# Ring-semaphore accounting on the Pool queue between the edge-row gathers and the rest of the destination prefetch

A Trainium2 kernel in raw Bass, reviewed for correctness before it was run.

## The reference

~~~python
import numpy as np
import jax
import jax.numpy as jnp
def _softmax(x, axis=-1):
    return jax.nn.softmax(x, axis=axis)
def _gelu(x):
    return jax.nn.gelu(x, approximate=True)
def _silu(x):
    return jax.nn.silu(x)
def _sigmoid(x):
    return jax.nn.sigmoid(x)
def _layernorm(x, axis=-1, eps=1e-05):
    m = jnp.mean(x, axis=axis, keepdims=True)
    v = jnp.var(x, axis=axis, keepdims=True)
    return (x - m) / jnp.sqrt(v + eps)
def _scatter_add(tgt, idx, src, axis=0):
    return tgt.at[idx].add(src)
def _segment_sum(src, seg, n):
    return jax.ops.segment_sum(src, seg, n)
kernel_name = 'mk_gnn_preln_d2_gnn_r64_608392'
def setup_inputs(seed: int=0):
    np.random.seed(seed)
    _w = jnp.asarray
    def _rec_inputs():
        import jax
        import jax.numpy as jnp
        _gk = jax.random.key(seed)
        x = -0.0005121 + 1.001 * jax.random.normal(jax.random.fold_in(_gk, 1), (100000, 64), jnp.float32)
        src = jax.random.randint(jax.random.fold_in(_gk, 2), (25000,), 0, 100000, jnp.int32)
        dst = jnp.minimum((100000 * jax.random.uniform(jax.random.fold_in(_gk, 3), (25000,)) ** 2.0).astype(jnp.int32), 99999)
        _o = jnp.argsort(dst, stable=True)
        src = src[_o]
        dst = dst[_o]
        edge_attr_3 = 0.000438201 + 0.99985 * jax.random.normal(jax.random.fold_in(_gk, 12), (25000, 3), jnp.float32)
        edge_weight = jax.random.uniform(jax.random.fold_in(_gk, 14), (25000,), jnp.float32, 0.0, 0.999999)
        return (x, src, dst, edge_attr_3, edge_weight)
    x, src, dst, edge_attr_3, edge_weight = _rec_inputs()
    def _L0_gnn_setup():
        import jax, jax.numpy as jnp
        import numpy as np
        N_NODES = 50000
        N_EDGES = 500000
        FEAT = 64
        HEADS = 4
        key = jax.random.key(seed)
        ks = jax.random.split(key, 8)
        x = jax.random.normal(ks[0], (N_NODES, FEAT), jnp.float32)
        edge_index = jax.random.randint(ks[1], (2, N_EDGES), 0, N_NODES)
        edge_vec = jax.random.normal(ks[2], (N_EDGES, 3), jnp.float32)
        edge_len = jax.random.uniform(ks[3], (N_EDGES,), jnp.float32)
        w_proj = jax.random.normal(ks[4], (HEADS, FEAT, FEAT), jnp.float32) / np.float32(np.sqrt(FEAT))
        xav = np.float32(np.sqrt(6.0 / (HEADS + FEAT)))
        radial_score = jax.random.uniform(ks[5], (HEADS, FEAT), jnp.float32, -xav, xav)
        tangential_score = jax.random.uniform(ks[6], (HEADS, FEAT), jnp.float32, -xav, xav)
        radial_distance_scale = jnp.array(1.0, jnp.float32)
        w_out = jax.random.normal(ks[7], (FEAT, FEAT), jnp.float32) / np.float32(np.sqrt(FEAT))
        return {'x': x, 'edge_index': edge_index, 'edge_vec': edge_vec, 'edge_len': edge_len, 'w_proj': w_proj, 'radial_score': radial_score, 'tangential_score': tangential_score, 'radial_distance_scale': radial_distance_scale, 'w_out': w_out}
    _L0_gnn_all = _L0_gnn_setup()
    _L0_gnn_in = {k: v for k, v in _L0_gnn_all.items() if k in ('w_proj', 'radial_score', 'tangential_score', 'radial_distance_scale', 'w_out')}
    del _L0_gnn_all
    def _L1_gnn_setup():
        import jax, jax.numpy as jnp
        import numpy as np
        N_NODES = 100000
        N_EDGES = 18750
        HID = 64
        N_LAYERS = 3
        GAMMA = -0.45
        ZETA = 1.05
        key = jax.random.key(seed)
        ks = jax.random.split(key, 8)
        s = 0.05
        return {'features': jax.random.normal(ks[0], (N_NODES, HID), jnp.float32), 'nb_W': jax.random.normal(ks[1], (N_LAYERS, HID, HID), jnp.float32) * s, 'nb_b': jnp.zeros((N_LAYERS, HID), jnp.float32), 'self_W': jax.random.normal(ks[2], (N_LAYERS, HID, HID), jnp.float32) * s, 'self_b': jnp.zeros((N_LAYERS, HID), jnp.float32), 'att1_W': jax.random.normal(ks[3], (N_LAYERS, 2 * HID, HID), jnp.float32) * s, 'att1_b': jnp.zeros((N_LAYERS, HID), jnp.float32), 'att2_W': jax.random.normal(ks[4], (N_LAYERS, HID, 1), jnp.float32) * s, 'att2_b': jnp.zeros((N_LAYERS, 1), jnp.float32), 'row': jax.random.randint(ks[5], (N_EDGES,), 0, N_NODES, jnp.int32), 'col': jax.random.randint(ks[6], (N_EDGES,), 0, N_NODES, jnp.int32)}
    _L1_gnn_all = _L1_gnn_setup()
    _L1_gnn_in = {k: v for k, v in _L1_gnn_all.items() if k in ('nb_W', 'nb_b', 'self_W', 'self_b', 'att1_W', 'att1_b', 'att2_W', 'att2_b')}
    del _L1_gnn_all
    return {'x': x, 'src': src, 'dst': dst, 'edge_attr_3': edge_attr_3, 'edge_weight': edge_weight, 'L0_gnn_w_proj': _L0_gnn_in['w_proj'], 'L0_gnn_radial_score': _L0_gnn_in['radial_score'], 'L0_gnn_tangential_score': _L0_gnn_in['tangential_score'], 'L0_gnn_radial_distance_scale': _L0_gnn_in['radial_distance_scale'], 'L0_gnn_w_out': _L0_gnn_in['w_out'], 'L1_gnn_nb_W': _L1_gnn_in['nb_W'], 'L1_gnn_nb_b': _L1_gnn_in['nb_b'], 'L1_gnn_self_W': _L1_gnn_in['self_W'], 'L1_gnn_self_b': _L1_gnn_in['self_b'], 'L1_gnn_att1_W': _L1_gnn_in['att1_W'], 'L1_gnn_att1_b': _L1_gnn_in['att1_b'], 'L1_gnn_att2_W': _L1_gnn_in['att2_W'], 'L1_gnn_att2_b': _L1_gnn_in['att2_b']}
def reference(x, src, dst, edge_attr_3, edge_weight, L0_gnn_w_proj, L0_gnn_radial_score, L0_gnn_tangential_score, L0_gnn_radial_distance_scale, L0_gnn_w_out, L1_gnn_nb_W, L1_gnn_nb_b, L1_gnn_self_W, L1_gnn_self_b, L1_gnn_att1_W, L1_gnn_att1_b, L1_gnn_att2_W, L1_gnn_att2_b):
    import jax
    import jax.numpy as jnp
    def _L0_gnn_ref(x, edge_index, edge_vec, edge_len, w_proj, radial_score, tangential_score, radial_distance_scale, w_out):
        import jax, jax.numpy as jnp
        import numpy as np
        N_NODES = 50000
        N_EDGES = 500000
        FEAT = 64
        HEADS = 4
        sender, receiver = (edge_index[0], edge_index[1])
        num_nodes = x.shape[0]
        proj = jnp.einsum('nf,hfg->nhg', x, w_proj)
        delta = proj[sender] - proj[receiver]
        radial_logits = jnp.einsum('ehf,hf->eh', delta, radial_score) - radial_distance_scale * edge_len[:, None]
        tangential_logits = jnp.einsum('ehf,hf->eh', delta, tangential_score)
        def seg_softmax_msg(logits):
            m = jax.ops.segment_max(logits, receiver, num_segments=num_nodes)
            e = jnp.exp(logits - m[receiver])
            s = jax.ops.segment_sum(e, receiver, num_segments=num_nodes)
            alpha = e / s[receiver]
            return jax.ops.segment_sum(alpha[:, :, None] * delta, receiver, num_segments=num_nodes)
        out = seg_softmax_msg(radial_logits) + seg_softmax_msg(tangential_logits)
        out = out.mean(axis=1)
        out = jnp.nan_to_num(out)
        return x + out @ w_out
    def _L1_gnn_ref(features, nb_W, nb_b, self_W, self_b, att1_W, att1_b, att2_W, att2_b, row, col):
        import jax, jax.numpy as jnp
        import numpy as np
        N_NODES = 100000
        N_EDGES = 18750
        HID = 64
        N_LAYERS = 3
        GAMMA = -0.45
        ZETA = 1.05
        n = features.shape[0]
        x = features
        out = features
        for l in range(N_LAYERS):
            f1 = jax.nn.relu(x[row] @ nb_W[l] + nb_b[l])
            f2 = jax.nn.relu(x[col] @ self_W[l] + self_b[l])
            h = jax.nn.relu(jnp.concatenate([f1, f2], axis=1) @ att1_W[l] + att1_b[l])
            log_alpha = (h @ att2_W[l] + att2_b[l])[:, 0]
            mask = jnp.clip(jax.nn.sigmoid(log_alpha) * (ZETA - GAMMA) + GAMMA, 0.0, 1.0)
            rowsum = jax.ops.segment_sum(mask, row, num_segments=n) + 1e-06
            d_inv_sqrt = jnp.clip(rowsum ** (-0.5), 0.0, 10.0)
            vals = mask * d_inv_sqrt[row] * d_inv_sqrt[col]
            x = jax.ops.segment_sum(vals[:, None] * x[col], row, num_segments=n)
            out = out + x
        return out
    edge_index = jnp.stack([src, dst])
    h = jnp.maximum(_layernorm(x, axis=-1), 0.0)
    x = x + _L0_gnn_ref(h, edge_index, edge_attr_3, edge_weight, L0_gnn_w_proj, L0_gnn_radial_score, L0_gnn_tangential_score, L0_gnn_radial_distance_scale, L0_gnn_w_out)
    h = jnp.maximum(_layernorm(x, axis=-1), 0.0)
    x = x + _L1_gnn_ref(h, L1_gnn_nb_W, L1_gnn_nb_b, L1_gnn_self_W, L1_gnn_self_b, L1_gnn_att1_W, L1_gnn_att1_b, L1_gnn_att2_W, L1_gnn_att2_b, src, dst)
    return x
_drawn_inputs = setup_inputs
def setup_inputs(seed=0):
    import zlib
    import numpy as np
    out = dict(_drawn_inputs(seed))
    spreads = {'L1_gnn_nb_b': (0.0, 0.8),
     'L1_gnn_self_b': (0.0, 0.8),
     'L1_gnn_att1_b': (0.0, 0.8),
     'L1_gnn_att2_b': (0.0, 0.311)}
    factors = {'edge_weight': 8.0,
     'L0_gnn_radial_score': 3.219,
     'L0_gnn_tangential_score': 3.19,
     'L1_gnn_self_W': 2.755}
    for name, (base, spread) in spreads.items():
        noise = np.random.default_rng([zlib.crc32(name.encode()), seed]).standard_normal(out[name].shape)
        drawn = base * np.exp(spread * noise) if base else spread * noise
        out[name] = jnp.asarray(drawn.astype(out[name].dtype))
    for name, factor in factors.items():
        out[name] = (out[name] * factor).astype(out[name].dtype)
    return out
~~~

## The kernel before

This version failed with a semaphore race:

~~~text
SemaphoreRace: PE (I-12129) waits for semaphore $172 ring0 >= 2048, which can be met by Pool (I-18934) (incremented it to 1984), Pool (I-18935) (incremented it to 2000), Pool (I-18936) (incremented it to 2016), Pool (I-18937) (incremented it to 2032), Pool (I-18938) (incremented it to 2048) and also by Pool (I-18934) (incremented it to 1984), Pool (I-18935) (incremented it to 2000), Pool (I-18936) (incremented it to 2016), Pool (I-18937) (incremented it to 2032), Pool (I-18938) (incremented it to 2048), Pool (I-18968) (incremented it to 2064), Pool (I-18969) (incremented it to 2080), Pool (I-18970) (incremented it to 2096), Pool (I-18971) (incremented it to 2112), Pool (I-18989) (incremented it to 2128), Pool (I-18990) (incremented it to 2144), Pool (I-18991) (incremented it to 2160), Pool (I-18992) (incremented it to 2176), Pool (I-19014) (incremented it to 2192), Pool (I-19015) (incremented it to 2208), Pool (I-19016) (incremented it to 2224), Pool (I-19017) (incremented it to 2240), Pool (I-19039) (incremented it to 2256), Pool (I-19040) (incremented it to 2272), Pool (I-19041) (incremented it to 2288), Pool (I-19042) (incremented it to 2304), Pool (I-19064) (incremented it to 2320), Pool (I-19065) (incremented it to 2336), Pool (I-19066) (incremented it to 2352), Pool (I-1906 [cut]
~~~

Parts that the change does not touch are left out, as marked.

~~~python
from contextlib import ExitStack
import numpy as np
import concourse.bass as bass
from concourse import mybir
F32 = mybir.dt.float32
BF16 = mybir.dt.bfloat16
I32 = mybir.dt.int32
ALU = mybir.AluOpType
ACT = mybir.ActivationFunctionType
AX = mybir.AxisListType
ds = bass.ds
P = 128
N, F = 100000, 64
E = 25000
HEADS, LAYERS = 4, 3
H8 = 2 * HEADS
GAMMA, ZETA = -0.45, 1.05
LN_EPS = 1e-5
TE = 126
CARRY = TE
T = 200
HT = T // 2
SLOTS = T * TE
C = 4
NCH = T // C
RING = 5
DEEP = 24
ROWF = 2 * F + 1
GRP = 5
NG = T // GRP
EP_ = 125
PAIRS_IN = 2 * 16 * T // RING
ROWS_IN = PAIRS_IN + 16 * T // RING
FIRST = 10
SORT = 32768
SW = SORT // P
HALF = N // 2
OFFSET = 1 << 23
FLIP = -2147483648 + 32767
NOWHERE = 2.0e6
FAR = 1.0e6
# ... lines 42 to 45 left out
USE_DST, USE_PUT, USE_POS = 0, 1, 2
LOW = -1.0e38
HUGE = 3.4028234663852886e38
HC = 8
KC = T // HC
SCAN = KC * TE
RW = 8
DCH = 96
DB = NCH
DA = DCH - DB
TAILP = (N - P * RW * DCH) // (2 * RW)
assert P * RW * DCH + 2 * RW * TAILP == N
def build(nc, a, out):
    ctx = ExitStack()
    with ctx:
        def sb(name, shape, dt=F32):
            return ctx.enter_context(nc.sbuf_tensor(name, shape, dt))
        def sem(name):
            return ctx.enter_context(nc.semaphore(name))
        def dram(name, shape, dt=F32):
            return nc.dram_tensor(name, shape, dt, kind="Internal").ap()
# ... lines 67 to 71 left out
        NTROW = 128 + T * 128 + 128
# ... lines 73 to 85 left out
        S = regs[:, :].bitcast(BF16).rearrange("p (t e) -> p t e", e=P)
# ... lines 87 to 92 left out
        KA, KB = b1[:, 0:512], b1[:, 512:1024]
        NI = b1[:, 1024:1536].bitcast(I32)
        NF = b1[:, 1536:2048]
        EI = b1[:, 2048:2560].bitcast(I32)
        T1t, T2t = b1[:, 2560:3072], b1[:, 3072:3584]
        SG = b1[:, 4352:4368]
        PI = b1[:, 4368:4369].bitcast(I32)
        PB = b1[:, 4369:4376].bitcast(I32)
        TR = b1[0:HT, 4400:4400 + 512].bitcast(I32)
# ... lines 102 to 106 left out
        ND = ndf[:, 0:254].rearrange("r (q j) -> r q j", j=127)
# ... lines 108 to 110 left out
        NE = b1[0:HT, 9080:9080 + 252].rearrange("r (q j) -> r q j", j=126)
        NLt = b1[0:HT, 9600:9602]
        FUt = b1[0:HT, 9602:9604]
        NX = ndf[0:RB1, 254:512]
        NXr = b2[0:RB1, 2000:2258]
        EX, EXr = b2[0:RB1, 2300:2556], b2[0:RB1, 2600:2856]
        NP, EP = b2[0:RB1, 2900:3158], b2[0:RB1, 3200:3456]
        SC, SN = b2[0:RB1, 3500:3756], b2[0:RB1, 3800:4056]
        FULL = b2[0:RB1, 4060:4061]
        N48 = b2[0:RB1, 4061:4062]
        SMB = b2[0:RB1, 4100:4228].bitcast(BF16)
        PIX = [b2[0:RB1, 4300 + k * RB1:4300 + (k + 1) * RB1] for k in range(2)]
        PADT = b1[0:1, 9700:9828]
        INIT = b1[0:100, 10000:11000]
# ... lines 125 to 132 left out
        G = sb("G", [P, 2, C, 2, F])
        XC = sb("XC", [P, 2, C, 2, F])
        SQ = sb("SQ", [P, 2, C, 2, F])
        VS = sb("VS", [P, 2, C, F])
        TS = sb("TS", [P, 2, C, F])
# ... lines 138 to 142 left out
        GR = regs[:, 0:DEEP * 8 * F].rearrange("p (r c d f) -> p r c d f", c=C, d=2, f=F)
        ROW = b2[:, 6000:6000 + 2 * C * ROWF].rearrange("p (b c f) -> p b c f", b=2, f=ROWF)
        DT = [regs[0:F + 1, k * GRP * P:(k + 1) * GRP * P] for k in range(2)]
        SE = sb("SE", [P, T, 2])
        Zs = [t_[:, :, :, :, :].rearrange("p b c d f -> p (b c d f)").rearrange("p (c h f) -> p c h f", c=C, f=F) for t_ in (G, XC)]
        ZTs = [SQ[:, :, :, :, :].rearrange("p b c d f -> p (b c d f)"), den[:, 1024:2048]]
        LGP = regs[:, 9480:9480 + T * H8]
        BT = den[:, 3200:4000].rearrange("p (t h) -> p t h", h=HEADS)
        NB = [den[:, k * 512:(k + 1) * 512].rearrange("p (t e) -> p t e", e=P) for k in range(2)]
        STg = [den[:, 2048 + k * 512:2560 + k * 512].rearrange("p (t e) -> p t e", e=P) for k in range(2)]
        IDS = den[0:64, 0:SCAN + 2]
        SQn = den[0:64, 0:SCAN]
        SAME = regs[0:64, 0:SCAN + 1]
        NEG = regs[0:64, 3160:3160 + SCAN + 1]
        SL = regs[0:64, 6320:6320 + SCAN]
        SP_ = regs[0:64, 9480:9480 + SCAN]
# ... lines 159 to 161 left out
        FLS = den[0:F, 4000:4400].rearrange("f (t k) -> f t k", k=2)
        AF, AB, BF_, BB = [den[0:F, k * 200:(k + 1) * 200] for k in range(4)]
        CF = den[0:F, 1024:1424].rearrange("f (k t) -> f k t", k=2)
        CT = den[0:HT, 1424:1680].rearrange("r (q f) -> r q f", f=F)
        FLB = [sb(f"FLB{o}", [F, 2, T]) for o in range(1)]
# ... lines 167 to 171 left out
        TAB = regs[:, 9500:9884].bitcast(BF16).rearrange("p (k j) -> p k j", k=3)
        four = lambda ap: ap.rearrange("p c d f -> p (c d) f")
        LR = [[regs[:, 6400 + b * 768 + n_ * 256:6656 + b * 768 + n_ * 256].rearrange("p (k f) -> p k f", f=F) for n_ in range(3)] for b in range(2)]
# ... lines 175 to 178 left out
        QI = [regs[:, 11880 + k * T1:11880 + (k + 1) * T1].bitcast(I32) for k in range(3)]
        far_r = regs[:, 12468:12468 + T1]
        ER = regs[0:RB1, 12670:12798].bitcast(BF16).rearrange("r (q j) -> r q j", q=2)
        FT = [den[:, b * 256:(b + 1) * 256] for b in range(2)]
        F12 = [den[:, 512 + b * 512:1024 + b * 512] for b in range(2)]
        HH = [den[:, 1536 + b * 256:1792 + b * 256] for b in range(2)]
        RB = [XC[:, b, 0:2].rearrange("p c d f -> p (c d f)").bitcast(BF16) for b in range(2)]
        OH = [SQ[:, b, 0:2].rearrange("p c d f -> p (c d f)").bitcast(BF16) for b in range(2)]
        PICK = [den[:, 1024 + k * 256:1280 + k * 256] for k in range(C)]
        Z = [den[:, 2048 + b * 256:2304 + b * 256].rearrange("p (k f) -> p k f", f=F) for b in range(2)]
        MR, PF, PB_, MT, DEGR = [den[0:RB1, 2560 + k * 256:2816 + k * 256] for k in range(5)]
        B1, B2, CARF, CARB = [den[0:1, 3840 + k * 100:3840 + k * 100 + RB1] for k in range(4)]
        X2 = den[0:1, 4240:4242]
        SUM = [G[:, b, 0:2].rearrange("p c d f -> p (c d) f") for b in range(2)]
# ... lines 193 to 205 left out
        SWAP = sb("SWAP", [P, P])
# ... lines 207 to 219 left out
        bank = [ctx.enter_context(nc.psum_tensor(f"bank{i}", [P, 512], F32)) for i in range(8)]
# ... lines 221 to 271 left out
        RUN_A, RUN_B = ("da", 0, 0), ("da", DA + 2, (DA + 2) // 3)
        LOOP_A, LOOP_B = ("dl", 0, 0), ("dl", DB, DB // 2)
        def dense_stores(k):
            return len(range(k, DA + 2, 3))
        def dense_first(v, tag, c, k, n, j, buf):
            X_, C_, _ = buf[k]
# ... lines 278 to 285 left out
        def dense_third(v, tag, c, k, n, buf):
            X_, C_, _ = buf[k]
# ... lines 288 to 397 left out
        def pair_need(c):
            return (32 * C) * (c // RING + 1)
        def first_in(k, n_=FIRST):
            return PAIRS_IN + (16 * C) * len(range(k, n_, RING))
        def rows_need(q):
            return first_in(q % RING) + (16 * GRP) * (q // RING + 1)
        def pairs(ap):
            return ap.rearrange("p c f -> p (c f)")
# ... lines 406 to 478 left out
        def row_carry(v, n_, is_max):
            R = crow[0:1, 0:320].rearrange("o (q k) -> o q k", k=5)
            last, frst, lp, ln_, full = [R[:, :, k] for k in range(5)]
            m = 63
            A_, B_ = carr[0:1, 128:192], carr[0:1, 192:256]
            A2_, B2_ = carr[0:1, 256:320], carr[0:1, 320:384]
            O = carr[0:1, 0:128].rearrange("o (q k) -> o q k", k=2)
# ... lines 486 to 508 left out
        def L0_dve(v):
            v.wait_ge(signal("e_in"), 16 * 3)
            for c in range(NCH):
                b = c % 2
                v.wait_ge(signal(f"ring{c % RING}"), pair_need(c))
                rows = GR[:, c % DEEP]
                norm_dve(v, "g", c, b, LOOP_A, dBuf, rows.rearrange("p c d f -> p (c d) f"))
# ... lines 516 to 558 left out
            for q in range(4):
                n_ = min(8, KC - 8 * q)
                v.wait_ge(signal("sm_back"), q + 1)
                B = bank[4 + q % 2][0:TE, 0:n_ * 64].rearrange("p (k r h c) -> p k r h c", r=2, h=HEADS, c=HC)
# ... lines 563 to 651 left out
        def L0_pe(pe):
            def turn(q):
                b = q % 2
                pe.wait_ge(signal(f"ring{q % RING}"), rows_need(q))
                if q >= 2:
                    pe.wait_ge(signal("d_ev"), q - 1)
# ... lines 658 to 727 left out
        def ring_need(use, i):
            k = i % RING
            return ROWS_IN + (16 * C) * (use * len(range(k, NC1, RING)) + i // RING + 1)
        def ahead(g, use, order, issue):
            for i, c in enumerate(order):
                landed = signal(f"ring{i % RING}")
                if i >= RING:
                    g.wait_ge(landed, ring_need(use, i - RING))
                for u in range(C * c, C * c + C):
                    issue(u).then_inc(landed, 16)
        def ahead_done(eng, use):
            for k in range(RING):
                eng.wait_ge(signal(f"ring{k}"), ROWS_IN + (16 * C) * ((use + 1) * len(range(k, NC1, RING))))
        FORWARD, REVERSED = list(range(NC1)), list(range(NC1))[::-1]
        def order_of(l):
# ... lines 743 to 1035 left out
        def L1_pe(pe):
# ... lines 1037 to 1041 left out
            for l in range(LAYERS):
                order = order_of(l)
                def turn(i, l=l, order=order):
# ... lines 1045 to 1051 left out
                    else:
                        pe.wait_ge(signal(f"ring{i % RING}"), ring_need(USE_POS + l, i))
                        for q in range(2):
                            ins = pe.transpose(bank[b][:, (2 + q) * P:(3 + q) * P], far[:, C * c + 2 * q:C * c + 2 * q + 2, :].rearrange("p h f -> p (h f)"), ident[:, :])
# ... lines 1056 to 1244 left out
                elif k <= 13:
                    v.tensor_scalar(cur, cur, SG[:, k:k + 1], None, ALU.mult)
                elif k == 14:
                    v.tensor_scalar(cur, cur, SG[:, 6:7], None, ALU.mult)
            if cur is not KA:
                v.tensor_copy(KA, cur)
            v.drain().then_inc(signal("sorted"), 1)
            v.wait_ge(signal("keys_back"), 32)
            v.tensor_scalar(D1, TR, 31, None, ALU.arith_shift_right)
            v.drain()
            v.tensor_scalar(D2, D1, FLIP, None, ALU.bitwise_and)
            v.tensor_copy(D3, D1)
            v.drain()
            v.tensor_tensor(D1, TR, D2, ALU.bitwise_xor)
            v.drain()
            v.tensor_scalar(D2, D1, 32767, None, ALU.bitwise_and)
            v.tensor_scalar(D1, D1, 15, None, ALU.logical_shift_right)
            v.drain()
            v.tensor_scalar(D4, D3, 2.0, 1.0, ALU.mult, ALU.add)
            v.drain()
            v.scalar_tensor_tensor(D4, D1, float(-(OFFSET >> 15)), D4, ALU.add, ALU.mult)
            v.drain()
            v.scalar_tensor_tensor(ndf, D3, float(HALF), D4, ALU.add, ALU.add)
            v.tensor_scalar(Et[:, :, 0:TE], D2[:, 0:254].rearrange("r (q j) -> r q j", j=127)[:, :, 0:TE], float(E - 1), None, ALU.min)
            v.tensor_scalar(EX, D2[0:RB1, 255:511], float(E - 1), None, ALU.min)
            v.drain()
            v.tensor_copy(NXr, NX[:, ::-1])
            v.tensor_copy(EXr, EX[:, ::-1])
            v.wait_ge(signal("iotas"), 1)
            v.tensor_scalar(N48, PI[0:RB1, :], 48.0, None, ALU.not_equal)
            v.tensor_scalar(row_of[:, :], PI, 49.0, -97.0, ALU.is_ge, ALU.mult)
            v.drain()
            v.scalar_tensor_tensor(row_of[:, :], PI, 2.0, row_of[:, :], ALU.mult, ALU.add)
            v.drain().then_inc(signal("natural1"), 1)
            v.tensor_copy(NTt[:, :, 0:TE], ND[:, :, 0:TE])
            v.tensor_copy(NTt[:, :, TE:TE + 1], ND[:, :, 0:1])
            v.tensor_copy(NTt[:, :, TE + 1:TE + 2], ND[:, :, TE - 1:TE])
            v.tensor_tensor(NE, ND[:, :, 0:TE], ND[:, :, 1:TE + 1], ALU.not_equal)
            v.tensor_tensor(FUt, ND[:, :, 0], ND[:, :, TE - 1], ALU.is_equal)
            v.drain()
            v.tensor_scalar(NLt, NE[:, :, TE - 1], -1.0, 1.0, ALU.mult, ALU.add)
            v.tensor_scalar(SIt[:, :, 0:TE], NE, -FAR, FAR, ALU.mult, ALU.add)
            v.drain()
            v.tensor_tensor(SIt[:, :, 0:TE], SIt[:, :, 0:TE], ND[:, :, 0:TE], ALU.add)
            v.drain().then_inc(signal("decoded"), 1)
            v.wait_ge(signal("laid1"), 1)
            v.tensor_copy(NP, bank[3][0:RB1, 0:258])
            v.tensor_copy(EP, bank[4][0:RB1, 0:256])
            v.drain()
            v.tensor_tensor(smr[:, :], NP[:, 1:258], NP[:, 0:257], ALU.is_equal)
            v.tensor_tensor(FULL, NP[:, 1:2], NP[:, 256:257], ALU.is_equal)
            v.drain()
            v.tensor_copy(SMB, smr[:, 0:256])
            v.tensor_copy(SN, smr[:, 1:257])
            v.drain()
            v.tensor_tensor(SN[:, 255:256], SN[:, 255:256], N48, ALU.mult)
            v.drain()
            v.scalar_tensor_tensor(SC, SN, FAR, NP[:, 1:257], ALU.mult, ALU.add)
            v.drain().then_inc(signal("decoded1"), 1)
            v.wait_ge(signal("tiles_turned"), 1)
            v.tensor_copy(node[0][:, :], bank[0][:, 0:T])
            v.tensor_copy(scat_i[0][:, 0:T], bank[1][:, 0:T])
            v.tensor_copy(perm_i[0][:, 0:T], bank[2][:, 0:T])
            v.wait_ge(signal("tiles_turned"), 2)
            halves = lambda b_: b_[:, 0:T1].rearrange("p (q h c) -> p q h c", q=2, h=2)
            v.tensor_scalar(pair_major(own_i), halves(bank[5]), float(N - 1), None, ALU.min)
            v.tensor_copy(pair_major(scat_i[1]), halves(bank[3]))
            v.tensor_copy(pair_major(perm_i[1]), halves(bank[4]))
            flags = [bank[5][0:1, 200 + k * RB1:200 + (k + 1) * RB1] for k in range(3)]
            v.tensor_copy(link[:, :], flags[0])
            v.tensor_copy(full[:, :], flags[1])
            v.tensor_copy(linkR[:, :], flags[2])
            v.drain()
            v.tensor_copy(CR2[:, :], linkR[:, 48::49])
            v.memset(link[:, 0:50:49], 0.0)
            v.drain()
            v.memset(linkR[:, 48::49], 0.0)
            v.drain()
            v.tensor_tensor(A1[:, 0:RB1 - 1], link[:, 1:RB1], full[:, 0:RB1 - 1], ALU.mult)
            v.memset(A2r[:, :], 0.0)
            v.drain()
            v.tensor_tensor(A2r[:, 0:RB1 - 1], linkR[:, 0:RB1 - 1], full[:, 1:RB1], ALU.mult)
            v.drain().then_inc(signal("indices_ready"), 1)
            v.wait_ge(signal("weights_in"), 16 * 16)
            v.wait_ge(signal("scores_c"), 2)
            v.memset(A2[F:F + 1, :], 0.0)
            v.drain()
            v.tensor_scalar(A2[F:F + 1, 0:HEADS], rscale[F:F + 1, :].broadcast_to([1, HEADS]), -1.0, None, ALU.mult)
            v.drain().then_inc(signal("scale_in"), 1)
            L0_dve(v)
            L1_dve(v)
        @block.scalar
        def _(s_):
            s_.wait_ge(signal("scores_t"), 1)
            s_.activation(wT, bank[6][0:F, :], ACT.Copy).then_inc(signal("scores_c"), 1)
            s_.wait_ge(signal("scores_t"), 2)
            s_.activation(A2[0:F, :], bank[7][0:F, 0:H8], ACT.Copy).then_inc(signal("scores_c"), 1)
            L0_act(s_)
            L1_act(s_)
        @block.tensor
        def _(pe):
            pe.wait_ge(signal("iotas"), 1)
            pe.wait_ge(signal("weights_in"), 16 * 16)
            for h in range(HEADS):
                ins = pe.transpose(bank[6][0:F, h * P:(h + 1) * P], wp4[:, h, :], ident[:, :])
            ins.then_inc(signal("scores_t"), 1)
            pe.wait_ge(signal("scores_c"), 1)
            for h in range(H8):
                ins = pe.matmul(bank[7][:, h:h + 1], wT[:, (h % HEADS) * P:(h % HEADS + 1) * P], rsT[:, h:h + 1], start=True, stop=True)
            ins.then_inc(signal("scores_t"), 1)
            for turn in range(1, 8):
                src = (KA, KB)[end_side[7 + turn - 1]]
                pe.wait_ge(signal("turn_in"), 2 * turn - 1)
                for q in range(4):
                    ins = pe.transpose(bank[0][:, q * P:(q + 1) * P], src[:, q * P:(q + 1) * P], ident[:, :])
                ins.then_inc(signal("turned"), 1)
                src = (KA, KB)[mid_side[turn - 1]]
                pe.wait_ge(signal("turn_in"), 2 * turn)
                for q in range(4):
                    ins = pe.transpose(bank[1][:, q * P:(q + 1) * P], src[:, q * P:(q + 1) * P], ident[:, :])
                ins.then_inc(signal("turned"), 1)
            pe.wait_ge(signal("natural1"), 1)
            for o_, t_, r_ in ((bank[3][0:RB1, 0:258], NX, NXr), (bank[4][0:RB1, 0:256], EX, EXr)):
                pe.matmul(o_, PIX[0], t_, start=True, stop=False)
                ins = pe.matmul(o_, PIX[1], r_, start=False, stop=True)
            ins.then_inc(signal("laid1"), 1)
            pe.wait_ge(signal("decoded"), 1)
            for n_, t_ in enumerate((NTt, SIt, Et)):
                for h in range(2):
                    ins = pe.transpose(bank[n_][:, h * HT:(h + 1) * HT], t_[:, h, :], ident[0:HT, 0:HT])
            ins.then_inc(signal("tiles_turned"), 1)
            pe.wait_ge(signal("decoded1"), 1)
            for n_, t_ in enumerate((SC, EP, NP[:, 1:257])):
                for q in range(2):
                    pe.transpose(bank[3 + n_][:, q * RB1:(q + 1) * RB1], t_[:, q * P:(q + 1) * P], ident[0:RB1, 0:RB1])
            for n_, t_ in enumerate((smr[:, 0:1], FULL, smr[:, 256:257])):
                ins = pe.matmul(bank[5][0:1, 200 + n_ * RB1:200 + (n_ + 1) * RB1], t_, ident[0:RB1, 0:RB1], start=True, stop=True)
            ins.then_inc(signal("tiles_turned"), 1)
            L0_pe(pe)
            L1_pe(pe)
        @block.gpsimd
        def _(g):
            top = g.to_reg(N - 1)
            for o in range(2):
                g.iota(EI[:, o * SW:(o + 1) * SW], [[1, SW]], base=0, channel_multiplier=SW)
            g.iota(PI, [[0, 1]], base=0, channel_multiplier=1)
            g.iota(posn, [[P, T1]], base=0, channel_multiplier=1)
            g.iota(stepn, [[1, 256]], base=0, channel_multiplier=0)
            g.memset(ident[:, :], 0.0)
            g.memset(SWAP[:, :], 0.0)
            for k in range(2):
                g.memset(PIX[k], 0.0)
            g.drain()
            g.tensor_copy(posv, posn)
            g.tensor_copy(steps[:, :], stepn)
            g.affine_select(ident[:, :], ident[:, :], [[-1, P]], ALU.not_equal, 1.0, base=0, channel_multiplier=1)
            g.affine_select(SWAP[:, 0:F], SWAP[:, 0:F], [[-1, F]], ALU.not_equal, 1.0, base=-F, channel_multiplier=1)
            g.affine_select(SWAP[:, F:P], SWAP[:, F:P], [[-1, F]], ALU.not_equal, 1.0, base=0, channel_multiplier=1)
            g.affine_select(PIX[0][:, 0:49], PIX[0][:, 0:49], [[-1, 49]], ALU.not_equal, 1.0, base=0, channel_multiplier=1)
            g.affine_select(PIX[1], PIX[1], [[1, RB1]], ALU.not_equal, 1.0, base=-146, channel_multiplier=1)
            g.drain().then_inc(signal("iotas"), 1)
            g.wait_ge(signal("e_in"), 16 * 3)
            for c in range(NCH):
                landed = signal(f"ring{c % RING}")
                if c >= RING:
                    g.wait_ge(landed, pair_need(c - RING))
                if c >= DEEP:
                    g.wait_ge(signal("g_row"), c - DEEP + 1)
                for k in range(C):
                    for d in range(2):
                        g.indirect_dma_start(GR[:, c % DEEP, k, d, :], None, a["x"],
                                             bass.IndirectOffsetOnAxis(ap=by_e[d][:, c * C + k:c * C + k + 1], axis=0),
                                             bounds_check=top, oob_is_err=False).then_inc(landed, 16)
            g.wait_ge(signal("indices_ready"), 1)
            g.wait_ge(signal("tables_out"), 16 * 3)
            def fetch_dst(c0, c1):
                for c in range(c0, c1):
                    landed = signal(f"ring{c % RING}")
                    if c - c0 >= RING:
                        g.wait_ge(landed, first_in(c % RING, c - RING + 1) if c0 == 0 else ring_need(USE_DST, c - RING))
                    for u in range(C * c, C * c + C):
                        g.indirect_dma_start(farf[:, u:u + 1], None, dstf_d, bass.IndirectOffsetOnAxis(ap=perm_i[1][:, u:u + 1], axis=0),
                                             bounds_check=top, oob_is_err=False).then_inc(landed, 16)
            for k in range(RING):
                g.wait_ge(signal(f"ring{k}"), PAIRS_IN)
            fetch_dst(0, FIRST)
            for k in range(RING):
                g.wait_ge(signal(f"ring{k}"), first_in(k))
            g.wait_ge(signal("nodes_out"), 16 * 5)
            g.wait_ge(signal("flags1"), 32)
            for b in range(2):
                g.wait_ge(signal(f"e_out{b}"), 16 * (NCH // 2))
            for q in range(NG):
                landed = signal(f"ring{q % RING}")
                if q >= RING:
                    g.wait_ge(landed, rows_need(q - RING))
                for t in range(q * GRP, (q + 1) * GRP):
                    g.indirect_dma_start(big[:, t, :], None, e_d, bass.IndirectOffsetOnAxis(ap=perm0[:, t:t + 1], axis=0),
                                         bounds_check=top, oob_is_err=False).then_inc(landed, 16)
            for k in range(RING):
                g.wait_ge(signal(f"ring{k}"), ROWS_IN)
            fetch_dst(FIRST, NC1)
            ahead(g, USE_PUT, FORWARD, lambda u: g.indirect_dma_start(
                pos_d, bass.IndirectOffsetOnAxis(ap=scat_i[1][:, u:u + 1], axis=0), posv[:, u:u + 1], None, bounds_check=top, oob_is_err=False))
            ahead_done(g, USE_PUT)
            g.tensor_copy(far_i[:, :], farf[:, :])
            g.drain()
            L0_pool(g, top)
            L1_pool(g, top)
mid_side, end_side = [], []
_INS = ["x", "src", "dst", "edge_weight", "L0_gnn_w_proj", "L0_gnn_radial_score", "L0_gnn_tangential_score",
        "L0_gnn_radial_distance_scale", "L0_gnn_w_out", "L1_gnn_nb_W", "L1_gnn_nb_b", "L1_gnn_self_W",
        "L1_gnn_self_b", "L1_gnn_att1_W", "L1_gnn_att1_b", "L1_gnn_att2_W", "L1_gnn_att2_b"]
def kernel(**inputs):
    import concourse.bacc as bacc
    from concourse.bass_utils import run_bass_kernel_spmd
    nc = bacc.Bacc("TRN2", target_bir_lowering=False, num_devices=1)
    arrays, a = {}, {}
    for name in _INS:
        value = np.ascontiguousarray(inputs[name])
        if value.ndim == 0:
            value = value.reshape(1)
        arrays["in_" + name] = value
        a[name] = nc.dram_tensor("in_" + name, value.shape, mybir.dt.from_np(value.dtype), kind="ExternalInput").ap()
    out = nc.dram_tensor("out_0", (N, F), F32, kind="ExternalOutput").ap()
    del mid_side[:], end_side[:]
    build(nc, a, out)
    r = run_bass_kernel_spmd(nc, [arrays], core_ids=[0])
    return r.results[0]["out_0"]
~~~

## The change

Up to the position scatter, Pool issues its indirect gathers and scatters through five ring semaphores whose counts only grow, phase by phase: feature pairs, the first ten destination chunks, edge rows, the remaining destination chunks, then the position scatter. Ten destination chunks are fetched before the rows to use time in which Pool would otherwise wait for the row table. The change makes Pool wait until each ring holds its full count for pairs, early destination chunks and rows before it puts further destination gathers on that ring. PE can then take its row counts as proof that the rows have landed.

~~~diff
--- before.py
+++ after.py
@@ -1441,9 +1441,9 @@
                 for t in range(q * GRP, (q + 1) * GRP):
                     g.indirect_dma_start(big[:, t, :], None, e_d, bass.IndirectOffsetOnAxis(ap=perm0[:, t:t + 1], axis=0),
                                          bounds_check=top, oob_is_err=False).then_inc(landed, 16)
             for k in range(RING):
-                g.wait_ge(signal(f"ring{k}"), ROWS_IN)
+                g.wait_ge(signal(f"ring{k}"), first_in(k) + 16 * T // RING)
             fetch_dst(FIRST, NC1)
             ahead(g, USE_PUT, FORWARD, lambda u: g.indirect_dma_start(
                 pos_d, bass.IndirectOffsetOnAxis(ap=scat_i[1][:, u:u + 1], axis=0), posv[:, u:u + 1], None, bounds_check=top, oob_is_err=False))
             ahead_done(g, USE_PUT)
~~~

## The check

The check is the build for the chip, then a run in the instruction-level simulator with its race detector on. The run must end, and the outputs must be finite and agree with the reference within bounds. The ways it can end:

A. it passes
B. a data race: two accesses to the same memory (SBUF, PSUM or DRAM) that nothing orders, a PSUM bank conflict among them
C. a semaphore race: a wait that different increments can meet, or an increment or clear that is not ordered with a wait and can change what the wait sees
D. deadlock or hang: instructions wait on each other for ever, whether the build finds the cycle, the simulator stops, or the run times out
E. NaN or inf turns up in an output or on the way
F. wrong values: finite, but they differ from the reference by more than the check allows
G. a read of memory that was never written or still holds another tile's data, or an access out of bounds
H. the build refuses the kernel: no space, an operand or instruction that the hardware rules do not allow, or a check of the builder such as low-precision accumulation
I. the chip stops the program with an error

## The review, before the run

The highest risk is ring counts at phase boundaries, because all phases add to the same five semaphores.

**Pairs.** There are 50 chunks, 10 per ring, and each issues 8 DMAs of 16, so a ring reaches 1280 = `PAIRS_IN`. DVE waits `pair_need(c)`, which ends at 1280. Pool waits `PAIRS_IN` on every ring before `fetch_dst(0, FIRST)`. Safe.

**Early destination chunks.** Ten chunks put two on each ring, each worth 64. The inner wait for c = 5..9 is `first_in(c % RING, c - RING + 1)` = 1344, exactly what has been issued on that ring. The closing wait `first_in(k)` is 1408 for every k. Safe.

**Rows.** There are 40 groups, 8 per ring, at 80 each, which adds 640 and ends at 2048. PE waits `rows_need(q)`, so q = 35..39 wait for 1408 + 640 = 2048. Pool issues group q only after `rows_need(q - RING)`, so only one group is open on a ring at a time.

**The changed wait.** `ROWS_IN` is 1920, which omits the 128 from the early chunks. The old wait could therefore pass with rows still in flight, and chunk 10 could supply part of PE's 2048. The Trainium skill's page on DMA describes this hazard of two in-flight DMAs sharing a semaphore. The new value `first_in(k) + 16 * T // RING` is 1408 + 640 = 2048 on all five rings. It equals the issued total, so 2064 cannot occur before every row increment. Pool may still run ahead of PE. It already does so on earlier row groups with the same exact-count rule, and the report names q = 35 rather than those.

**Remaining destination chunks.** Chunks 10 to 14 start on drained rings. At c = 15 the wait is `ring_need(USE_DST, 10)` = 1920 + 64·3 = 2112, which matches 2048 + 64. The early chunks count as the first two in this formula, so `ROWS_IN` stays the right base there. The index ranges imply T1 = 196 and NC1 = 49, so rings 0..3 end at 1920 + 640 and ring 4 at 1920 + 576.

**Destination to position scatter.** The last five destination chunks are not drained before `ahead(g, USE_PUT, ...)`. No visible wait names their totals. The next wait on ring 0 is 1920 + 64·11, the sum of everything issued, so only the full set meets it. Ring 4 gives 1920 + 64·10, also the full set. `ahead_done(g, USE_PUT)` is exact before `far_i` is copied from `farf`, so all destination gathers have landed by then.

**Deadlock.** Every row gather is issued before the new wait, and the row loop waits only on rings that Pool itself feeds. No visible wait there requires PE progress. The stronger wait needs no later instruction, so it closes no cycle.

**Data.** The early gather follows `indices_ready` and `tables_out`. Row gathers follow `nodes_out`, `flags1` and both `e_out` waits. The edit changes no address, shape, dtype or arithmetic; it only delays later DMAs. `16 * T // RING` evaluates to 640 without truncation.

**Least trusted.** The omitted layer code deserves the least trust. PE waits `ring_need(USE_POS + l, i)` there, and the last five chunks of a layer must be drained or dependency-ordered before the next layer reuses the ring. The `farf` allocation is also hidden, so an alias with live `regs` or `b1` data cannot be excluded. Another engine waiting on the bare `ROWS_IN` would be wrong, but none is visible. The counts used downstream are unchanged by the split.

A 0.74, B 0.06, C 0.09, D 0.03, E 0.01, F 0.04, G 0.02, H 0.005, I 0.005.

Forecast: A.

## The result

The version passed the check. It also gave the right result on a Trainium2 chip.

## Why

**What the earlier run shows.** The failing wait is `rows_need(q)` on ring 0 with value 2048. Since `first_in(0)` is 1280 + 64·2 = 1408, and each row group adds 16·5 = 80, only q = 35 gives 1408 + 80·8 = 2048. The five Pool instructions I-18934 to I-18938, which carry the count from 1968 to 2048 (reported as 1984 up to 2048), are therefore the gathers of row group 35.

The next ring-0 increments are I-18968 to I-18971, from 2064 to 2112. Between them lie 29 instruction numbers. Groups 36 to 39 account for 4 waits and 20 gathers, and the five closing waits make 29. So I-18968 to I-18971 are destination chunk 10.

**Why the old wait did nothing.** Before group 35, Pool had already waited for `rows_need(30)` = 1408 + 80·7 = 1968. The closing wait for `ROWS_IN` = 1920 was below that, so it was met on arrival. Group 35 could be in flight when chunk 10 started, and chunk 10's completions could fill part of PE's 2048. `ROWS_IN` counts pairs and rows only. It omits the 128 that `fetch_dst(0, FIRST)` adds on each ring before the rows.

**Why the new wait holds.** `first_in(k) + 16 * T // RING` is 1408 + 640 = 2048 for every k from 0 to 4, since ten early chunks put two on each ring. That is all that has been issued on the ring at that line, so only the full set meets it. No gather of `fetch_dst(FIRST, NC1)` can then count towards a PE row wait. The earlier row groups were already kept apart by `g.wait_ge(landed, rows_need(q - RING))`.

**Why later counts still agree.** Chunk 15 waits for `ring_need(USE_DST, 10)` = 1920 + 64·3 = 2112. The early chunks are counted there as the first two of the ring, so the base of 1920 is right. The first position scatters start without a wait. The next wait on ring 0, at i = 5, is 1920 + 64·11 = 2624 with NC1 = 49, inferred from the index shapes. That again equals the total issued, so it can be met in one way only. `ahead_done(g, USE_PUT)` comes before `g.tensor_copy(far_i[:, :], farf[:, :])`, which covers the destination data.

**Why nothing hangs.** Every gather the new wait needs is issued above it in Pool's own stream. The row loop waits only on rings that Pool feeds, and each t has its own slot `big[:, t, :]`, so no reader must release one.

**Slips that would have broken it (none run).**
- Waiting for `first_in(k)` alone would be met at once and leave the race in place.
- Raising `ROWS_IN` itself to 2048 would move every later `ring_need`. Chunk 15 would wait for 2048 + 192 = 2240 with only 2112 issued, and Pool would stop for ever.
- A value of 2064 would exceed the issued count and stop Pool at the wait itself.

**What is not settled.** The pass shows that the omitted layer code agrees with these counts, but not by which lines. The time Pool now spends waiting for the last row groups was not measured.

## On a chip

The chip run of this version gave the right result, but one correct run fixes neither the order in which DMA completions arrive nor whether the old version would have gone wrong there (not run). The Trainium skill's page on DMA says that a DMA's engines finish independently, and that two DMAs in flight on one semaphore were seen on trn2 to release a wait before the first had fully landed. The ordering therefore rests on the exact count in the code rather than on the chip run.

## The review in hindsight

The forecast was right. The deciding step was "It equals the issued total, so 2064 cannot occur before every row increment", worked out as 1408 + 640 on all five rings. The second necessary step was following the count forward: 2112 at chunk 15, and 1920 + 64·11 at the first wait of the position scatter. That showed that `ROWS_IN` could stay as the base of `ring_need` although it was wrong as a drain value.

One argument was weaker than it looked. The review supported the exact-count rule by noting that the report "names q = 35 rather than those". The printed report shows one wait and is cut, so silence about the other groups proves little. The line `g.wait_ge(landed, rows_need(q - RING))` carries that point by itself. The instruction numbers in the report could also have been counted out: the 29 numbers between I-18938 and I-18968 identify chunk 10 as the intruder.

## What to carry to other kernels

When one phase of DMAs on a shared, ever-growing semaphore is split and part of it moved ahead of another phase, recompute every phase-boundary wait as the total issued on that ring at that line. A drain value below the issued total lets DMAs still in flight mix with the next phase's, and a wait in another engine can then be met by the wrong increments. Check separately the formulas that use the same constant as a base for later counts: here `ROWS_IN` was wrong as a drain value and right as the base of `ring_need`.
